# A change to a kernel

A Trainium2 kernel in raw Bass. Each change is traced through the code before it is run; then its result is given, and at the end why.

## The kernel

This version passes the check below. Parts that the changes do not touch are left out, as marked.

~~~python
from contextlib import ExitStack
import concourse.bass as bass
from concourse import mybir
ALU = mybir.AluOpType
ACT = mybir.ActivationFunctionType
AX_X = mybir.AxisListType.X
F32 = mybir.dt.float32
BF16 = mybir.dt.bfloat16
I32 = mybir.dt.int32
P = 128
N = 6250
E = 100000
F = 128
H = 8
D = F // H
NW = -(-N // P)
NP = NW * P
# ... lines 18 to 20 left out
G = 4
NT = -(-(E // P + NW) // (2 * G)) * 2 * G
# ... lines 23 to 25 left out
C_ATTR, C_DST, C_SL, C_ID = 8, 10, 11, 12
# ... lines 27 to 42 left out
def semaphores(nc, stack, names):
    return [stack.enter_context(nc.semaphore(n)) for n in names.split()]
# ... lines 45 to 48 left out
    def enter_context(self, context):
        got = super().enter_context(context)
        self.taken.append(got)
        return got
def wait_count(eng, sem, count):
    if not isinstance(count, int) or count > 0:
        eng.wait_ge(sem, count)
def constants(c):
    nc, k = c.nc, c.stack
    sb = lambda n, s, d: k.enter_context(nc.sbuf_tensor(n, s, d))
    c.iota = sb("iota", [P, P], F32)
    c.iotab = sb("iota_by_tile", [P, P, PG], BF16)
    c.ident = sb("ident", [P, P], F32)
    c.identb = sb("identb", [P, P], BF16)
    c.tri = sb("tri", [P, P], BF16)
    c.ones = sb("ones", [P, P], BF16)
# ... lines 65 to 70 left out
    (s_set, s_lane) = semaphores(nc, c.sems, "const_set lane_number")
# ... lines 72 to 99 left out
            def _(act):
                act.wait_ge(s_lane, 2)
                act.activation(c.mark[:, :], lf[:, :], ACT.Exp, scale=-MARK)
                act.activation(c.unmark[:, :], lf[:, :], ACT.Exp, scale=MARK)
# ... lines 104 to 117 left out
        def _(pool):
            pool.memset(e.ids["src"][tail, LASTE:ET], NW * P).then_inc(s_def, 1)
            pool.memset(e.ids["dst"][tail, LASTE:ET], 0).then_inc(s_def, 1)
            pool.memset(e.attr[tail, LASTE * 2:ET * 2], 0.0).then_inc(e.s_tail, 1)
            pool.memset(e.mask[tail, LASTE * H:ET * H], 0.0).then_inc(e.s_tail, 1)
            pool.wait_ge(s_def, 2)
            pool.wait_ge(e.s_tail, 2)
            pool.memset(c.rfill[:, :, :], 0.0).then_inc(s_zero, 1)
            pool.wait_ge(s_zero, 1)
            pool.memset(c.rfill[:, :, C_SL:C_ID + 1], -1.0).then_inc(s_zero, 1)
            pool.memset(c.fill[:, :], 0.0).then_inc(e.s_tail, 1)
            pool.memset(e.rec[:, :, C_ID + 1:R], 0.0).then_inc(s_rcopy, 1)
        @block.sync
        def _(sp):
            sp.wait_ge(s_def, 2)
            for s in SIDES:
                for to, given in edge_parts(e.ids[s], a[s], 1):
                    sp.dma_start(to, given).then_inc(s_ids, 16)
            sp.wait_ge(e.s_tail, 2)
            for buf, name, n in ((e.attr, "edge_attr_2", 2), (e.mask, "edge_attr_8", H)):
                for to, given in edge_parts(buf, a[name].rearrange("e c -> (e c)"), n):
                    sp.dma_start(to, given).then_inc(e.s_in, 16)
            sp.wait_ge(s_zero, 2)
        @block.vector
        def _(dve):
            dve.wait_ge(s_ids, 64)
            dve.tensor_scalar(e.tmpi[:, :], e.ids["src"][:, :], 7, None, ALU.arith_shift_right).then_inc(s_win, 1)
            dve.wait_ge(s_win, 1)
            dve.tensor_copy(e.hi[:, :], e.tmpi[:, :]).then_inc(s_win, 1)
            dve.wait_ge(s_win, 2)
            dve.tensor_scalar(e.tmpi[:, :], e.ids["src"][:, :], P - 1, None, ALU.bitwise_and).then_inc(s_lane, 1)
            dve.wait_ge(s_lane, 1)
            dve.tensor_copy(e.lane[:, :], e.tmpi[:, :]).then_inc(s_lane, 1)
            dve.tensor_copy(e.rec[:, :, C_SL], e.tmpi[:, :]).then_inc(s_lane, 1)
        @block.scalar
        def _(act):
            act.wait_ge(s_ids, 64)
            act.activation(e.rec[:, :, C_ID], e.ids["src"][:, :], ACT.Copy).then_inc(s_rcopy, 1)
            act.activation(e.rec[:, :, C_DST], e.ids["dst"][:, :], ACT.Copy).then_inc(s_rcopy, 1)
# ... lines 157 to 165 left out
def each_pair(eng, step, lead=0, lag=0):
# ... lines 167 to 179 left out
def count_nodes(c, e):
    nc = c.nc
    s_win, s_lane, s_mm, s_step, s_turn, s_past, s_row, s_cnt, s_pre = semaphores(
        nc, c.sems, "count_windows count_lanes counted base_step ends_turned tile_past tile_windows "
        "node_counts nodes_before")
    s_z, s_f, s_io, s_rec = semaphores(nc, c.sems, "zero_set float_masks tile_iota record_attrs")
    with ExitStack() as t:
        sb = lambda n, s, d: t.enter_context(nc.sbuf_tensor(n, s, d))
# ... lines 188 to 209 left out
            def _(sp):
                for j in range(NT // RF):
                    sp.dma_start(c.rec_dram[:, j * RF * R:(j + 1) * RF * R],
                                 c.rfill[:, :, :].rearrange("p t r -> p (t r)")).then_inc(c.s_rfill, 16)
            @block.gpsimd
            def _(pool):
                pool.memset(zero[:, :], 0.0).then_inc(s_z, 1)
                pool.memset(endc[:, :], 1e9).then_inc(s_z, 1)
                pool.iota(tii[:, :], pattern=[[1, CT], [CT, CHUNKS]], base=0, channel_multiplier=0).then_inc(s_io, 1)
                pool.wait_ge(s_io, 1)
                pool.tensor_copy(tio[:, :], tii[:, :]).then_inc(s_io, 1)
                pool.memset(e.start[:, NW:WC], NOSLOT).then_inc(s_z, 1)
            @block.scalar
            def _(act):
                act.activation(onef[:, :], c.ones[:, :], ACT.Copy).then_inc(s_f, 1)
                act.activation(trif[:, :], c.tri[:, :], ACT.Copy).then_inc(s_f, 1)
                act.wait_ge(e.s_in, 64)
                act.activation(e.rec[:, :, 0:H], e.mask[:, :].rearrange("p (t h) -> p t h", h=H), ACT.Copy).then_inc(s_rec, 1)
                act.activation(e.rec[:, :, C_ATTR:C_ATTR + 2], e.attr[:, :].rearrange("p (t h) -> p t h", h=2),
                               ACT.Copy).then_inc(s_rec, 1)
# ... lines 230 to 292 left out
    (s_turn,) = semaphores(nc, c.sems, "scatter_turn")
    (s_x, s_kout, s_w, s_bias, s_parts, s_mm, s_qv, s_k) = semaphores(
        nc, c.sems, "x_in k_out w_in qkv_bias place_parts qkv_ready qv_read k_read")
    with ExitStack() as t:
        sb = lambda n, s, d: t.enter_context(nc.sbuf_tensor(n, s, d))
# ... lines 298 to 541 left out
RING = 4
def each_group(eng, step, lead=0, lag=0, groups=NG, rings=1):
# ... lines 544 to 550 left out
def group_at(g, r, by, groups=NG):
# ... lines 552 to 561 left out
def load_records(c):
# ... lines 563 to 565 left out
    with ExitStack() as t:
        rows = t.enter_context(nc.sbuf_tensor("lane_rows", [P, LB, P], BF16))
        ps = [t.enter_context(nc.psum_tensor(f"ps_lanes{b}", [P, 1024], BF16)) for b in range(2)]
        with nc.Block() as block:
            @block.sync
            def _(sp):
                for j in range(LB):
                    t0, n = j * P, min(P, NT - j * P)
                    sp.dma_start(c.rec[:, t0:t0 + n, :].rearrange("p t r -> p (t r)"),
                                 c.rec_dram[:, t0 * R:(t0 + n) * R]).then_inc(s_r[j], 16)
                for j in range(LB):
                    t0, n = j * P, min(P, NT - j * P)
                    sp.wait_ge(s_row, j + 1)
                    sp.dma_start(c.lanes_dram[t0:t0 + n, :], rows[0:n, j, :]).then_inc(s_out, 16)
                sp.wait_ge(s_out, 16 * LB)
            @block.vector
            def _(dve):
                for j in range(LB):
                    t0, n = j * P, min(P, NT - j * P)
                    dve.wait_ge(s_r[j], 16)
                    dve.tensor_copy(c.lane[:, t0:t0 + n], c.rec[:, t0:t0 + n, C_SL]).then_inc(s_l, 1)
            @block.tensor
            def _(pe):
                for j in range(LB):
                    t0, n = j * P, min(P, NT - j * P)
                    pe.wait_ge(s_l, j + 1)
                    wait_count(pe, s_row, j - 1)
                    pe.transpose(ps[j % 2][0:n, 0:P], c.lane[:, t0:t0 + n], c.identb[:, :]).then_inc(s_t, 1)
            @block.scalar
            def _(act):
                for j in range(LB):
                    n = min(P, NT - j * P)
                    act.wait_ge(s_t, j + 1)
                    act.activation(rows[0:n, j, :], ps[j % 2][0:n, 0:P], ACT.Copy).then_inc(s_row, 1)
def lanes_of(c, t0, n):
    flat = c.lanes_dram.rearrange("t n -> (t n)")
    return row_vector(flat[bass.ds(t0 * P, n * P)], n * P)
def score(c):
# ... lines 604 to 610 left out
    s_turn, s_init = semaphores(nc, c.sems, "sc_gather_turn sc_init")
# ... lines 612 to 614 left out
    with ExitStack() as t:
        sb = lambda n, s, d: t.enter_context(nc.sbuf_tensor(n, s, d))
# ... lines 617 to 627 left out
        with nc.Block() as block:
            @block.sync
            def _(sp):
                def lanes(g, r):
                    wait_count(sp, s_oht, g - 1)
                    sp.dma_start(lane_rows[:, r % 2, :], lanes_of(c, g * SG, SG)).then_inc(s_lr[r % 2], 16)
                each_group(sp, lanes, rings=2, groups=NS)
# ... lines 635 to 656 left out
            def _(dve):
# ... lines 658 to 669 left out
                flat = dot[:, :, :].rearrange("p k h -> p (k h)")
# ... lines 671 to 700 left out
            def _(act):
                def lines(g, r):
                    if r % 2 == 0:
                        return
                    act.wait_ge(s_line, g + 1)
                    act.activation(c.sc[:, bass.ds((g - 1) * GH, P)], psl[:, 0:P], ACT.Copy).then_inc(s_kept, 2)
                    act.wait_ge(s_idt, g + 1)
                    wait_count(act, s_steps, g - 1)
                    if not (isinstance(g, int) and g == 1):
                        act.activation(c.idt[:, 0:1], c.idt[:, P:P + 1], ACT.Copy).then_inc(s_shift, 2)
                        act.wait_ge(s_shift, g - 1)
                    act.activation(c.idt[:, 1:P + 1], psi[:, 0:P], ACT.Copy).then_inc(s_idk, 2)
                each_group(act, lines, rings=2, groups=NS)
# ... lines 714 to 747 left out
        sb = lambda n, s, d: t.enter_context(nc.sbuf_tensor(n, s, d))
# ... lines 749 to 844 left out
            def _(act):
                for q in range(QUARTERS):
                    qs = slice(q * QL, (q + 1) * QL)
                    act.wait_ge(s_less, q + 1)
                    act.activation(s[:, qs], s[:, qs], ACT.Exp).then_inc(s_exp, 1)
# ... lines 850 to 864 left out
def weigh(c):
# ... lines 866 to 871 left out
    s_turn, s_added, s_pad = semaphores(nc, c.sems, "we_scatter_turn we_sum_free we_padded")
# ... lines 873 to 877 left out
    with ExitStack() as t:
        sb = lambda n, s, d: t.enter_context(nc.sbuf_tensor(n, s, d))
# ... lines 880 to 896 left out
        with nc.Block() as block:
            @block.gpsimd
            def _(pool):
                def scatter(g, r):
                    pool.wait_ge(s_out, g + 1)
                    pool.wait_ge(s_idx, g + 1)
                    pool.sem_inc(s_turn, 1)
                    for k in range(G):
                        wait_count(pool, s_sent[k], 16 * g)
                        pool.sem_inc(s_added, 1)
                        pool.indirect_dma_start(c.acc_dram[k][:, :], bass.IndirectOffsetOnAxis(ap=idx[:, r, k:k + 1], axis=0),
                                                rows[:, r, k, 0:F], None, compute_op=ALU.add).then_inc(s_sent[k], 16)
                each_group(pool, scatter)
                for k in range(G):
                    pool.wait_ge(s_sent[k], 16 * NG)
            @block.vector
            def _(dve):
# ... lines 914 to 924 left out
                def front(g, r):
                    wait_count(dve, s_tr, g - 1)
                    rec = c.rec[:, bass.ds(g * G, G), :]
                    lane_onehot(dve, c, g * G, G, oh[:, r % 2]).then_inc(s_oh, 1)
                    wait_count(dve, s_same, g - RING + 1)
                    dve.tensor_copy(dst[:, r, :], rec[:, :, C_DST]).then_inc(s_dst, 1)
                    wait_count(dve, s_pick, g - RING + 1)
                    dve.tensor_scalar(away[:, r, :], rec[:, :, C_DST], c.trash[:, 0:1], None,
                                      ALU.subtract).then_inc(s_away, 1)
                def alike(g, r):
# ... lines 935 to 937 left out
                    dve.tensor_tensor(same[:, b], psd[:, :].rearrange("p (k e) -> p k e", k=G),
                                      dst[:, r, :].unsqueeze(2).to_broadcast([P, G, P]), ALU.is_equal).then_inc(s_same, 1)
                def weighed(g, r):
# ... lines 941 to 945 left out
                    dve.tensor_tensor(con[:, b, :, 0:F].rearrange("p k (h d) -> p k h d", d=D),
                                      psv[b][:, :].rearrange("p (k h d) -> p k h d", h=H, d=D),
                                      ex.unsqueeze(3).to_broadcast([P, G, H, D]), ALU.mult).then_inc(s_con, 1)
                def test(g, r):
                    b = r % 2
                    dve.wait_ge(s_out, g + 1)
                    dve.scalar_tensor_tensor(out=first[:, b, :], in0=rows[:, r, :, F], scalar=c.unmark[:, 0:1],
                                             in1=c.two[:, :], op0=ALU.mult, op1=ALU.is_lt).then_inc(s_first, 1)
                def choose(g, r):
                    b = r % 2
                    dve.wait_ge(s_first, g + 1)
                    dve.tensor_tensor(pick[:, b, :], first[:, b, :], away[:, r, :], ALU.mult).then_inc(s_pick, 1)
# ... lines 958 to 973 left out
            def _(act):
                def weights(g):
# ... lines 976 to 998 left out
            def _(pe):
                pe.wait_ge(s_pad, 1)
# ... lines 1001 to 1045 left out
BW = 4
BATCHES = NW // BW + 1
CH = 7
def each_batch(eng, step, lead=0, lag=0):
# ... lines 1050 to 1062 left out
    for by, work in works:
# ... lines 1064 to 1067 left out
def row_vector(v, n):
    return v.rearrange("(o n) -> o n", o=1).to_broadcast([P, n])
def bias_rows(pe, ps, one, bias, m):
    pe.matmul(ps[:, 0:m * F].rearrange("p (w f) -> p w f", f=F), one[:, :],
              bias[:, :].unsqueeze(1).to_broadcast([1, m, F]), start=True, stop=False)
def normalise_table(c, name, rows, last):
    nc = c.nc
    (s_eps, s_sum, s_mean, s_cen, s_sq, s_var, s_std, s_rstd, s_norm, s_out) = semaphores(
        nc, c.sems, " ".join(f"{name}_{n}" for n in "eps sum mean centred square var std rstd normed out".split()))
    with ExitStack() as t:
        sb = lambda n, s, d: t.enter_context(nc.sbuf_tensor(name + n, s, d))
# ... lines 1079 to 1086 left out
        with nc.Block() as block:
            @block.gpsimd
            def _(pool):
                pool.memset(eps[:, :], EPS).then_inc(s_eps, 1)
            @block.vector
            def _(dve):
                def subtotal(j, ws):
                    dve.tensor_reduce(total[:, ws], table[:, ws, :], AX_X, ALU.add).then_inc(s_sum, 1)
                def means(j, ws):
                    dve.wait_ge(s_sum, j + 1)
                    dve.tensor_scalar(mean[:, ws], total[:, ws], 1.0 / F, None, ALU.mult).then_inc(s_mean, 1)
                def centre(j, ws):
                    dve.wait_ge(s_mean, j + 1)
                    dve.tensor_tensor(table[:, ws, :], table[:, ws, :],
                                      mean[:, ws].unsqueeze(2).to_broadcast([P, CH, F]), ALU.subtract).then_inc(s_cen, 1)
                def variance(j, ws):
                    dve.wait_ge(s_sq, j + 1)
                    dve.tensor_reduce(var[:, ws], sq[:, j % 2], AX_X, ALU.add).then_inc(s_var, 1)
# ... lines 1105 to 1107 left out
                def scale(j, ws):
                    dve.wait_ge(s_rstd, j + 1)
                    dve.tensor_tensor(table[:, ws, :], table[:, ws, :],
                                      rstd[:, ws].unsqueeze(2).to_broadcast([P, CH, F]), ALU.mult).then_inc(s_norm, 1)
                for j in range(NW // CH + 2):
                    for by, work in ((0, subtotal), (-2, inverse), (0, means), (-2, scale), (0, centre), (-1, variance)):
                        if 0 <= j + by < NW // CH:
                            work(j + by, slice((j + by) * CH, (j + by + 1) * CH))
            @block.scalar
            def _(act):
# ... lines 1118 to 1122 left out
                def deviations(j):
                    ws = slice(j * CH, (j + 1) * CH)
                    act.wait_ge(s_var, j + 1)
                    act.activation(std[:, ws], var[:, ws], ACT.Sqrt, bias=eps[:, 0:1], scale=1.0 / F).then_inc(s_std, 1)
# ... lines 1127 to 1132 left out
            def _(sp):
# ... lines 1134 to 1140 left out
                if last < P:
                    sp.dma_start(rows[(NW - 1) * P:(NW - 1) * P + last, :],
                                 c.work[0:last, (NW - 1) * F:NW * F]).then_inc(s_out, 16)
                    stores += 1
                sp.wait_ge(s_out, 16 * stores)
def middle(c, a):
# ... lines 1147 to 1149 left out
    (s_w, s_set, s_sum, s_tr, s_acc, s_o, s_res, s_tot, s_mean, s_cen, s_sq, s_var, s_std, s_rstd, s_norm, s_xtr, s_x1t,
     s_ab, s_b, s_part, s_rest) = semaphores(nc, c.sems, names)
    s_in = semaphores(nc, c.sems, "mi_in0 mi_in1")
# ... lines 1153 to 1158 stand in the diff
        part = sb("mi_parts", [P, 2, 2, BW * F], F32)
        tot = sb("mi_totals", [P, 2, BW * F], F32)
        accs = sb("mi_accs", [P, 2, BW * P], F32)
# ... lines 1162 to 1168 left out
        rstd = sb("mi_rstds", [P, 2, BW], F32)
        rest = sb("mi_rests", [P, 2, BW * F], F32)
        bt = sb("mi_bts", [P, 2, BW, F], F32)
# ... lines 1172 to 1180 stand in the diff
        psa = [t.enter_context(nc.psum_tensor(f"ps_mi_a{b}", [P, 512], F32)) for b in range(2)]
        psb = [t.enter_context(nc.psum_tensor(f"ps_mi_b{b}", [P, 512], F32)) for b in range(2)]
        size = batch_size
        nodes = lambda g: slice(g * BW * P, g * BW * P + size(g) * P)
        def works(step, *order):
            for by, work in order:
                if 0 <= step + by < BATCHES:
                    work(step + by, (step + by) % 2, size(step + by))
# ... lines 1189 to 1197 stand in the diff
                    pool.wait_ge(s_b, g + 1)
                    pool.dma_start(batch_rows(c.b_dram, g), bt[:, b, 0:m, :]).then_inc(s_bo[b], 16)
                for g in range(BATCHES):
                    store(g, g % 2, size(g))
                for b in range(2):
                    pool.wait_ge(s_bo[b], 16 * len(range(b, BATCHES, 2)))
                    pool.wait_ge(s_xo[b], 16 * len(range(b, BATCHES, 2)))
            @block.sync
            def _(sp):
                def load(g, b, m):
                    wait_count(sp, s_sum, 3 * (g - 1))
# ... lines 1209 to 1227 stand in the diff
                flat = lambda v: v.rearrange("p w f -> p (w f)")
                def sums(g, b, m):
                    n = m * F
                    rows = lambda k: flat(cin[:, b, k])[:, 0:n]
# ... lines 1232 to 1237 left out
                def residual(g, b, m):
# ... lines 1239 to 1243 left out
                    dve.tensor_tensor(flat(y[:, b])[:, 0:n], pso[b][:, 0:n], flat(xr[:, b])[:, 0:n], ALU.add).then_inc(s_res, 1)
                    dve.wait_ge(s_res, g + 1)
                    dve.tensor_reduce(total[:, b, 0:m], y[:, b, 0:m, :], AX_X, ALU.add).then_inc(s_tot, 1)
                    dve.wait_ge(s_tot, g + 1)
                    dve.tensor_scalar(mean[:, b, 0:m], total[:, b, 0:m], 1.0 / F, None, ALU.mult).then_inc(s_mean, 1)
                    dve.wait_ge(s_mean, g + 1)
                    dve.tensor_tensor(y[:, b, 0:m, :], y[:, b, 0:m, :], mean[:, b, 0:m].unsqueeze(2).to_broadcast([P, m, F]),
                                      ALU.subtract).then_inc(s_cen, 1)
                def variance(g, b, m):
                    dve.wait_ge(s_sq, g + 1)
                    dve.tensor_reduce(var[:, b, 0:m], sq[:, 0:m, :], AX_X, ALU.add).then_inc(s_var, 1)
                def scale(g, b, m):
# ... lines 1256 to 1258 left out
                    dve.tensor_tensor(y[:, b, 0:m, :], y[:, b, 0:m, :], rstd[:, b, 0:m].unsqueeze(2).to_broadcast([P, m, F]),
                                      ALU.mult).then_inc(s_norm, 1)
                def first_rest(g, b, m):
                    n = m * F
                    dve.wait_ge(s_part, 3 * g + 1)
                    dve.tensor_tensor(rest[:, 0, 0:n], psa[b][:, 0:n], c.tab[:, 0, nodes(g)], ALU.subtract).then_inc(s_rest, 1)
                def second_rest(g, b, m):
                    n = m * F
# ... lines 1267 to 1278 stand in the diff
                    act.activation(sq[:, 0:m, :], y[:, b, 0:m, :], ACT.Square).then_inc(s_sq, 1)
                def deviations(g, b, m):
                    act.wait_ge(s_var, g + 1)
                    act.activation(std[:, b, 0:m], var[:, b, 0:m], ACT.Sqrt, bias=eps[:, 0:1], scale=1.0 / F).then_inc(s_std, 1)
                def first_part(g, b, m):
                    act.wait_ge(s_ab, g + 1)
                    act.activation(c.tab[:, 0, nodes(g)], psa[b][:, 0:m * F], ACT.Copy).then_inc(s_part, 1)
# ... lines 1286 to 1289 left out
                def later_part(j):
                    def work(g, b, m):
                        act.wait_ge(s_rest, 2 * g + j)
                        act.activation(c.tab[:, j, nodes(g)], rest[:, j - 1, 0:m * F], ACT.Copy).then_inc(s_part, 1)
                    return work
# ... lines 1295 to 1300 left out
                    act.activation(c.x1t[:, nodes(g)], psx[:, 0:m * P], ACT.Copy).then_inc(s_x1t, 1)
                for step in range(-2, BATCHES + 1):
                    works(step, (0, squares), (-1, first_part), (0, deviations), (-1, destination_half), (2, sums_in),
# ... lines 1304 to 1310 stand in the diff
                    for k in range(m):
                        ins = pe.transpose(pst[:, k * P:(k + 1) * P], tot[:, b, k * F:(k + 1) * F], c.ident[:, :])
# ... lines 1313 to 1322 stand in the diff
                    ins.then_inc(s_o, 1)
                def turn_rows(g, b, m):
                    pe.wait_ge(s_norm, g + 1)
                    wait_count(pe, s_x1t, g)
                    for k in range(m):
                        ins = pe.transpose(psx[:, k * P:(k + 1) * P], y[:, b, k, :], c.ident[:, :])
                    ins.then_inc(s_xtr, 1)
                def halves(g, b, m):
# ... lines 1331 to 1398 stand in the diff
             "ed_o ed_f ed_sums ed_added ed_bias")
    (s_w, s_pad, s_ohf, s_tr, s_att, s_oht, s_idx, s_at, s_z, s_h, s_o, s_f, s_sum,
# ... lines 1401 to 1414 stand in the diff
        b2k = sb("b_2_rows", [P, F], BF16)
        lane_rows = sb("ed_lane_rows", [P, 2, 2 * GP], BF16)
        ohf = sb("ed_ohf", [P, RING, G, P], F32)
# ... lines 1418 to 1421 left out
        attr = sb("ed_attrs", [P, RING, P], BF16)
# ... lines 1423 to 1426 left out
        pso = [t.enter_context(nc.psum_tensor(f"ps_ed_o{b}", [P, 512], F32)) for b in range(2)]
        pss = [t.enter_context(nc.psum_tensor(f"ps_ed_s{b}", [P, 512], F32)) for b in range(2)]
        with nc.Block() as block:
            @block.sync
            def _(sp):
                sp.dma_start(w2[:, :], a["eW2"]).then_inc(s_w, 16)
                sp.dma_start(b2[:, :], row_vector(a["eb2"], F)).then_inc(s_w, 16)
                def lanes(g, r):
                    if r % 2 == 0:
                        wait_count(sp, s_oht, g - 2)
                        sp.dma_start(lane_rows[:, r // 2, :], lanes_of(c, g * G, 2 * G)).then_inc(s_lr[r // 2], 16)
# ... lines 1438 to 1444 stand in the diff
                    pool.sem_inc(s_turn, 1)
                    for k in range(G):
                        pool.indirect_dma_start(bg[:, r, k * F:(k + 1) * F], None, c.b_dram[:, :],
                                                bass.IndirectOffsetOnAxis(ap=idx[:, r, k:k + 1], axis=0)
                                                ).then_inc(s_b[r], 16)
                each_group(pool, gather)
            @block.vector
            def _(dve):
                def index(g, r):
                    wait_count(dve, s_b[r], (g - r) * (16 * G // RING))
                    dve.tensor_copy(idx[:, r, :], c.rec[:, bass.ds(g * G, G), C_DST]).then_inc(s_idx, 1)
                def front(g, r):
                    dve.wait_ge(s_lr[r // 2], ring_count(g, r, 16))
                    wait_count(dve, s_z, g - RING + 1)
# ... lines 1459 to 1462 left out
                    dve.tensor_copy(attr[:, r, 0:K].rearrange("p (j x) -> p j x", j=3),
                                    parts[:, bass.ds(g * 6 * G, 6 * G)].unsqueeze(1).to_broadcast([P, 3, 6 * G])
                                    ).then_inc(s_at, 1)
                def by_edges(g, r):
                    wait_count(dve, s_sum, g - RING + 1)
                    dve.tensor_tensor(ohf[:, r], c.iota[:, :].unsqueeze(1).to_broadcast([P, G, P]),
                                      c.lane[:, bass.ds(g * G, G)].unsqueeze(2).to_broadcast([P, G, P]),
# ... lines 1470 to 1477 left out
                def step(g, r):
                    for by, work in ((3, index), (2, front), (0, by_edges), (-3, back)):
                        at, slot, there = group_at(g, r, by)
                        if there:
                            work(at, slot)
                dve.memset(c.vals[:, :], 0.0).then_inc(s_add, 1)
                dve.wait_ge(s_pad, 1)
                dve.wait_ge(s_w, 32)
                n = 0
                for j in range(3):
                    dve.tensor_copy(b2p[:, j, :], b2[:, :]).then_inc(s_bias, 1)
                    n += 1
                    dve.wait_ge(s_bias, n)
                    if j < 2:
                        dve.tensor_tensor(b2[:, :], b2[:, :], b2p[:, j, :], ALU.subtract).then_inc(s_bias, 1)
                        n += 1
                        dve.wait_ge(s_bias, n)
                dve.tensor_scalar(b2k[:, :], b2p[:, 0, :], c.ident[:, 0:1], None, ALU.mult).then_inc(s_bias, 1)
                for j in (1, 2):
                    n += 1
                    dve.wait_ge(s_bias, n)
                    dve.scalar_tensor_tensor(out=b2k[:, :], in0=b2p[:, j, :], scalar=c.ident[:, j:j + 1],
                                             in1=b2k[:, :], op0=ALU.mult, op1=ALU.add).then_inc(s_bias, 1)
                each_group(dve, step, lead=3, lag=3, rings=2)
            @block.scalar
            def _(act):
                def turned(g, r):
                    act.wait_ge(s_tr, g + 1)
                    wait_count(act, s_z, g - 1)
                    act.activation(att[:, r % 2, :], pst[:, 0:P], ACT.Copy).then_inc(s_att, 1)
                def hidden(g, r):
                    act.wait_ge(s_z, g + 1)
# ... lines 1510 to 1523 left out
            def _(pe):
                pe.wait_ge(s_w, 32)
                pe.wait_ge(s_bias, 8)
                def turn(g, r):
                    pe.wait_ge(s_at, g + 1)
                    wait_count(pe, s_att, g)
                    pe.transpose(pst[:, 0:P], attr[:, r, :], c.identb[:, :]).then_inc(s_tr, 1)
                def inputs(g, r):
# ... lines 1532 to 1545 left out
                    ins.then_inc(s_z, 1)
# ... lines 1547 to 1556 left out
                def sums(g, r):
# ... lines 1558 to 1571 left out
def node_mlp(c, a):
    nc = c.nc
    s_w, s_set, s_pre, s_hid, s_o, s_res = semaphores(nc, c.sems, "nm_in nm_set nm_pre nm_hid nm_o nm_res")
    s_x = semaphores(nc, c.sems, "nm_x1_in0 nm_x1_in1")
    with ExitStack() as t:
        sb = lambda n, s, d: t.enter_context(nc.sbuf_tensor(n, s, d))
# ... lines 1578 to 1580 left out
        b1 = sb("b_n1", [P, 1], F32)
        b2 = sb("b_n2", [1, F], F32)
        one = sb("nm_one", [1, P], F32)
# ... lines 1584 to 1586 left out
        pso = [t.enter_context(nc.psum_tensor(f"ps_nm_o{b}", [P, 512], F32)) for b in range(2)]
        with nc.Block() as block:
            @block.gpsimd
            def _(pool):
                pool.memset(one[:, :], 1.0).then_inc(s_set, 1)
            @block.sync
            def _(sp):
                sp.dma_start(wx[:, :], a["nW1"][0:F, :]).then_inc(s_w, 16)
                sp.dma_start(wa[:, :], a["nW1"][F:2 * F, :]).then_inc(s_w, 16)
                sp.dma_start(w2[:, :], a["nW2"]).then_inc(s_w, 16)
                sp.dma_start(b1[:, :], a["nb1"].rearrange("(n o) -> n o", o=1)).then_inc(s_w, 16)
                sp.dma_start(b2[:, :], a["nb2"].rearrange("(o n) -> o n", o=1)).then_inc(s_w, 16)
                def load(g, b):
                    wait_count(sp, s_res, g - 1)
                    sp.dma_start(xr[:, b, 0:batch_size(g), :], batch_rows(c.x1_dram, g)).then_inc(s_x[b], 16)
                each_batch(sp, load)
            @block.tensor
            def _(pe):
                pe.wait_ge(s_w, 80)
                pe.wait_ge(s_set, 1)
# ... lines 1607 to 1621 left out
            def _(act):
                act.wait_ge(s_w, 80)
                def hidden(g, b):
                    n = batch_size(g) * P
                    act.wait_ge(s_pre, g + 1)
                    wait_count(act, s_o, g - 1)
                    act.activation(hid[:, b, 0:n], psh[b][:, 0:n], ACT.Silu, bias=b1[:, 0:1]).then_inc(s_hid, 1)
                each_batch(act, hidden)
            @block.vector
            def _(dve):
                def add(g, b):
                    m = batch_size(g)
                    dve.wait_ge(s_x[b], batch_count(g, b))
                    dve.wait_ge(s_o, g + 1)
                    dve.tensor_tensor(c.work[:, bass.ds(g * BW * F, m * F)], pso[b][:, 0:m * F],
                                      xr[:, b, 0:m, :].rearrange("p w f -> p (w f)"), ALU.add).then_inc(s_res, 1)
                each_batch(dve, add)
def clear_semaphores(c, sems):
    nc = c.nc
    with nc.Block() as block:
        @block.gpsimd
        def _(pool):
            for s in sems:
                pool.sem_clear(s)
def program(nc, a, out):
    with ExitStack() as stack:
        c = Ctx()
        c.nc, c.stack = nc, stack
        dram = lambda n, s: nc.dram_tensor(n, s, F32, kind="Internal").ap()
        c.k_dram = dram("k_rows_dram", [NP, F])
        c.b_dram = dram("b_rows_dram", [NP, F])
        c.x1_dram = dram("x1_rows_dram", [NP, F])
        c.rec_dram = dram("records_dram", [P, NT * R])
        c.lanes_dram = nc.dram_tensor("lanes_dram", [NT, P], BF16, kind="Internal").ap()
# ... lines 1656 to 1659 left out
        sb = lambda st, n, s, d: st.enter_context(nc.sbuf_tensor(n, s, d))
        with Epoch() as c.sems:
            constants(c)
            c.tab = sb(stack, "tab", [P, 3, NP], BF16)
            c.qtab = c.tab[:, :, :].rearrange("p j n -> p (j n)")[:, 0:2 * NP].bitcast(F32)
            c.lane = sb(stack, "lanes", [P, NT], BF16)
            c.rec = sb(stack, "records", [P, NT, R], F32)
            with ExitStack() as values:
                c.vtab = sb(values, "value_tab", [P, NP], F32)
                with ExitStack() as st:
# ... lines 1670 to 1674 left out
                    e.rec = c.rec[:, 0:ET, :]
                    c.rfill = sb(st, "rfill", [P, RF, R], F32)
                    c.fill = sb(st, "zero_rows", [P, ZC * F], F32)
                    with ExitStack() as st2:
                        e.tmpi = sb(st2, "tmp_int", [P, ET], I32)
                        e.attr = sb(st2, "attr_in", [P, ET * 2], F32)
# ... lines 1681 to 1684 left out
                with ExitStack() as st:
                    c.sc = sb(st, "scores", [P, LINE], F32)
                    with ExitStack() as st2:
# ... lines 1688 to 1691 left out
                        score(c)
                        softmax(c)
                    weigh(c)
# ... lines 1695 to 1702 stand in the diff
            normalise_table(c, "norm2", out, LAST)
def kernel(**inputs):
    import numpy as np
# ... lines 1706 to 1721 left out
~~~

## The check

Each version is built for the chip and then run in the instruction-level simulator with its race detector on. The run must end, and the outputs must be finite and agree with the reference within bounds. A version can fail by a data race, a semaphore race, a deadlock, NaN or inf, wrong values, a read of memory that it has not written, or a refusal by the build. The simulator fills memory that was never written with NaN and refuses most reads of bytes that still belong to an earlier tile.

## Change 1, to the kernel above

~~~diff
--- before.py
+++ after.py
@@ -1153,6 +1153,10 @@
     s_x = semaphores(nc, c.sems, "mi_x_in0 mi_x_in1")
     s_bo = semaphores(nc, c.sems, "mi_b_out0 mi_b_out1")
     s_xo = semaphores(nc, c.sems, "mi_x1_out0 mi_x1_out1")
+    s_ap, s_ar, s_wr, s_wz, s_wp, s_sel, s_bias, s_bo_in = semaphores(
+        nc, c.sems, "mi_attr_part mi_attr_rest mi_attr_w mi_attr_w_zeroed mi_attr_w_part mi_attr_select mi_bias mi_bias_in")
+    K = 9 * 2 * G
+    AT = NT // BATCHES
     with ExitStack() as t:
         sb = lambda n, s, d: t.enter_context(nc.sbuf_tensor(n, s, d))
         cin = sb("mi_rows", [P, 2, ACC, BW, F], F32)
@@ -1172,9 +1176,14 @@
         eps = sb("mi_eps", [P, 1], F32)
         wo = sb("w_o", [P, F], F32)
         w1 = sb("w_1", [P, 2 * F], F32)
-        bo = sb("b_o", [1, F], F32)
-        b1 = sb("b_1", [1, F], F32)
-        one = sb("mi_one", [1, P], F32)
+        bo = sb("b_o", [P, F], F32)
+        bop = sb("b_o_parts", [P, 3, F], BF16)
+        bok = sb("b_o_rows", [P, F], BF16)
+        arest = sb("mi_attr_rests", [P, AT, 2], F32)
+        wr = sb("mi_attr_wr", [P, F], F32)
+        wp = sb("mi_attr_wps", [P, 3, F], BF16)
+        pair = sb("mi_attr_pair", [P, K // 2], F32)
+        sel = sb("mi_attr_sels", [P, 3, G], F32)
         pst = t.enter_context(nc.psum_tensor("ps_mi_t", [P, 512], F32))
         psx = t.enter_context(nc.psum_tensor("ps_mi_x", [P, 512], F32))
         pso = [t.enter_context(nc.psum_tensor(f"ps_mi_o{b}", [P, 512], F32)) for b in range(2)]
@@ -1189,9 +1198,14 @@
         with nc.Block() as block:
             @block.gpsimd
             def _(pool):
-                pool.memset(one[:, :], 1.0).then_inc(s_set, 1)
+                pool.memset(wr[:, :], 0.0).then_inc(s_wz, 1)
                 pool.memset(eps[:, :], EPS).then_inc(s_set, 1)
                 pool.memset(xr[:, :, :, :], 0.0).then_inc(s_set, 1)
+                pool.wait_ge(s_wz, 1)
+                for n in range(K // 2):
+                    pool.dma_start(wr[2 * n:2 * n + 2, :], a["eW1"][2 * F:2 * F + 2, :]).then_inc(s_wr, 16)
+                for n in range(3):
+                    pool.dma_start(wr[K + n:K + n + 1, :], a["eb1"].rearrange("(o n) -> o n", o=1)).then_inc(s_wr, 16)
                 def store(g, b, m):
                     pool.wait_ge(s_norm, g + 1)
                     pool.dma_start(batch_rows(c.x1_dram, g), y[:, b, 0:m, :]).then_inc(s_xo[b], 16)
@@ -1209,19 +1223,18 @@
                     for n in range(ACC):
                         sp.dma_start(cin[:, b, n, 0:m, :], batch_rows(c.acc_dram[n], g)).then_inc(s_in[b], 16)
                     if g == 0:
-                        sp.wait_ge(s_set, 3)
+                        sp.wait_ge(s_set, 2)
                     wait_count(sp, s_res, g - 1)
                     if m == BW:
                         sp.dma_start(xr[:, b, :, :], batch_rows(a["x"], g)).then_inc(s_x[b], 16)
                     else:
                         sp.dma_start(xr[0:LAST, b, 0, :], a["x"][N - LAST:N, :]).then_inc(s_x[b], 16)
+                sp.dma_start(bo[:, :], row_vector(a["bo"], F)).then_inc(s_bo_in, 16)
                 for step in range(BATCHES):
                     if step == 1:
                         sp.dma_start(wo[:, :], a["WoT"]).then_inc(s_w, 16)
-                        sp.dma_start(bo[:, :], a["bo"].rearrange("(o n) -> o n", o=1)).then_inc(s_w, 16)
                         sp.dma_start(w1[:, 0:F], a["eW1"][0:F, :]).then_inc(s_w, 16)
                         sp.dma_start(w1[:, F:2 * F], a["eW1"][F:2 * F, :]).then_inc(s_w, 16)
-                        sp.dma_start(b1[:, :], a["eb1"].rearrange("(o n) -> o n", o=1)).then_inc(s_w, 16)
                     works(step, (0, load))
             @block.vector
             def _(dve):
@@ -1267,12 +1280,77 @@
                     dve.wait_ge(s_part, 3 * g + 2)
                     wait_count(dve, s_part, 3 * g)
                     dve.tensor_tensor(rest[:, 1, 0:n], rest[:, 0, 0:n], c.tab[:, 1, nodes(g)], ALU.subtract).then_inc(s_rest, 1)
-                dve.wait_ge(s_set, 3)
+                def bias_of_sums():
+                    dve.wait_ge(s_bo_in, 16)
+                    n = 0
+                    for j in range(3):
+                        dve.tensor_copy(bop[:, j, :], bo[:, :]).then_inc(s_bias, 1)
+                        n += 1
+                        dve.wait_ge(s_bias, n)
+                        if j < 2:
+                            dve.tensor_tensor(bo[:, :], bo[:, :], bop[:, j, :], ALU.subtract).then_inc(s_bias, 1)
+                            n += 1
+                            dve.wait_ge(s_bias, n)
+                    dve.tensor_scalar(bok[:, :], bop[:, 0, :], c.ident[:, 0:1], None, ALU.mult).then_inc(s_bias, 1)
+                    for j in (1, 2):
+                        n += 1
+                        dve.wait_ge(s_bias, n)
+                        dve.scalar_tensor_tensor(out=bok[:, :], in0=bop[:, j, :], scalar=c.ident[:, j:j + 1],
+                                                 in1=bok[:, :], op0=ALU.mult, op1=ALU.add).then_inc(s_bias, 1)
+                flats = arest[:, :, :].rearrange("p (g k) j -> p g (k j)", k=G)
+                def attribute(i):
+                    def work(g, b, m):
+                        view = c.attr_parts[:, g * 6 * AT:(g + 1) * 6 * AT].rearrange(
+                            "p (g i x) -> p g i x", i=3, x=2 * G)[:, :, i, :]
+                        if i == 0:
+                            wait_count(dve, s_ap, 3 * g)
+                            dve.tensor_copy(arest[:, :, :], c.rec[:, g * AT:(g + 1) * AT, C_ATTR:C_ATTR + 2]).then_inc(s_ar, 1)
+                            dve.wait_ge(s_ar, 3 * g + 1)
+                        else:
+                            dve.wait_ge(s_ap, 3 * g + i)
+                            done = c.attr_parts[:, g * 6 * AT:(g + 1) * 6 * AT].rearrange(
+                                "p (g i x) -> p g i x", i=3, x=2 * G)[:, :, i - 1, :]
+                            dve.tensor_tensor(flats, flats, done, ALU.subtract).then_inc(s_ar, 1)
+                            dve.wait_ge(s_ar, 3 * g + i + 1)
+                        dve.tensor_copy(view, flats).then_inc(s_ap, 1)
+                    return work
+                def attribute_weights():
+                    dve.wait_ge(s_wr, 16 * (K // 2 + 3))
+                    for i in range(3):
+                        dve.tensor_copy(wp[:, i, :], wr[:, :]).then_inc(s_wp, 1)
+                        dve.wait_ge(s_wp, 2 * i + 1)
+                        dve.tensor_tensor(wr[:, :], wr[:, :], wp[:, i, :], ALU.subtract).then_inc(s_wp, 1)
+                        dve.wait_ge(s_wp, 2 * i + 2)
+                    dve.tensor_reduce(pair[:, :], c.ident[:, 0:K].rearrange("p (n a) -> p n a", a=2), AX_X,
+                                      ALU.add).then_inc(s_sel, 1)
+                    dve.wait_ge(s_sel, 1)
+                    dve.tensor_reduce(sel[:, :, :], pair[:, :].rearrange("p (j i k) -> p j k i", j=3, i=3), AX_X,
+                                      ALU.add).then_inc(s_sel, 1)
+                    dve.wait_ge(s_sel, 2)
+                    dve.tensor_tensor(sel[:, :, :], sel[:, :, :], c.ident[:, K:K + 3].unsqueeze(2).to_broadcast([P, 3, G]),
+                                      ALU.add).then_inc(s_sel, 1)
+                    dve.wait_ge(s_sel, 3)
+                    n = 3
+                    for k in range(G):
+                        dve.tensor_scalar(c.attr_weights[:, k, :], wp[:, 0, :], sel[:, 0, k:k + 1], None,
+                                          ALU.mult).then_inc(s_sel, 1)
+                        n += 1
+                        for i in (1, 2):
+                            dve.wait_ge(s_sel, n)
+                            dve.scalar_tensor_tensor(out=c.attr_weights[:, k, :], in0=wp[:, i, :], scalar=sel[:, i, k:k + 1],
+                                                     in1=c.attr_weights[:, k, :], op0=ALU.mult, op1=ALU.add).then_inc(s_sel, 1)
+                            n += 1
+                dve.wait_ge(s_set, 2)
                 for step in range(-2, BATCHES + 1):
-                    works(step, (0, residual), (2, sums), (0, variance), (-1, first_rest), (0, scale), (-1, second_rest))
+                    if step == -2:
+                        bias_of_sums()
+                    if step == BATCHES - 4:
+                        attribute_weights()
+                    works(step, (0, residual), (2, sums), (0, attribute(0)), (0, variance), (-1, first_rest), (0, attribute(1)),
+                          (0, scale), (-1, second_rest), (0, attribute(2)))
             @block.scalar
             def _(act):
-                act.wait_ge(s_set, 3)
+                act.wait_ge(s_set, 2)
                 def squares(g, b, m):
                     act.wait_ge(s_cen, g + 1)
                     wait_count(act, s_var, g)
@@ -1304,7 +1382,6 @@
                           (-1, later_part(1)), (0, rows_turned), (-1, later_part(2)))
             @block.tensor
             def _(pe):
-                pe.wait_ge(s_set, 1)
                 def turn(g, b, m):
                     pe.wait_ge(s_sum, 3 * g + 3)
                     wait_count(pe, s_acc, g)
@@ -1313,10 +1390,12 @@
                     ins.then_inc(s_tr, 1)
                 def project(g, b, m):
                     if g == 0:
-                        pe.wait_ge(s_w, 80)
+                        pe.wait_ge(s_w, 48)
+                        pe.wait_ge(s_bias, 8)
                     pe.wait_ge(s_acc, g + 1)
                     wait_count(pe, s_res, g - 1)
-                    bias_rows(pe, pso[b], one, bo, m)
+                    pe.matmul(pso[b][:, 0:m * F].rearrange("p (w f) -> p w f", f=F), c.ones[:, :],
+                              bok[:, :].unsqueeze(1).to_broadcast([P, m, F]), start=True, stop=False)
                     for k in range(m):
                         ins = pe.matmul(pso[b][:, k * F:(k + 1) * F], accs[:, b, k * P:(k + 1) * P], wo[:, :],
                                         start=False, stop=(k == m - 1))
@@ -1331,68 +1410,13 @@
                     pe.wait_ge(s_x1t, g + 1)
                     wait_count(pe, s_rest, 2 * (g - 2) + 1)
                     wait_count(pe, s_b, g - 1)
-                    bias_rows(pe, psa[b], one, b1, m)
                     for k in range(m):
                         x = c.x1t[:, (g * BW + k) * P:(g * BW + k + 1) * P]
-                        pe.matmul(psa[b][:, k * F:(k + 1) * F], x, w1[:, 0:F], start=False, stop=(k == m - 1))
+                        pe.matmul(psa[b][:, k * F:(k + 1) * F], x, w1[:, 0:F], start=True, stop=True)
                         ins = pe.matmul(psb[b][:, k * F:(k + 1) * F], x, w1[:, F:2 * F], start=True, stop=True)
                     ins.then_inc(s_ab, 1)
                 for step in range(-2, BATCHES + 1):
                     works(step, (1, project), (-1, halves), (2, turn), (0, turn_rows))
-def attribute_parts(c, a, parts, weights):
-    nc = c.nc
-    s_w, s_part, s_rest, s_wp, s_sel, s_z = semaphores(nc, c.sems, "ap_w ap_part ap_rest ap_wp ap_sel ap_zeroed")
-    K = 9 * 2 * G
-    with ExitStack() as t:
-        sb = lambda n, s, d: t.enter_context(nc.sbuf_tensor(n, s, d))
-        rest = sb("ap_rests", [P, NT, 2], F32)
-        wr = sb("ap_wr", [P, F], F32)
-        wp = sb("ap_wps", [P, 3, F], BF16)
-        pair = sb("ap_pair", [P, K // 2], F32)
-        sel = sb("ap_sels", [P, 3, G], F32)
-        with nc.Block() as block:
-            @block.gpsimd
-            def _(pool):
-                pool.memset(wr[:, :], 0.0).then_inc(s_z, 1)
-            @block.sync
-            def _(sp):
-                sp.wait_ge(s_z, 1)
-                for n in range(K // 2):
-                    sp.dma_start(wr[2 * n:2 * n + 2, :], a["eW1"][2 * F:2 * F + 2, :]).then_inc(s_w, 16)
-            @block.vector
-            def _(dve):
-                view = lambda i: parts.rearrange("p (g i x) -> p g i x", i=3, x=2 * G)[:, :, i, :]
-                flat = rest[:, :, :].rearrange("p (g k) j -> p g (k j)", k=G)
-                attrs = c.rec[:, :, C_ATTR:C_ATTR + 2]
-                dve.tensor_copy(rest[:, :, :], attrs).then_inc(s_rest, 1)
-                dve.wait_ge(s_rest, 1)
-                for i in range(3):
-                    dve.tensor_copy(view(i), flat).then_inc(s_part, 1)
-                    dve.wait_ge(s_part, i + 1)
-                    if i < 2:
-                        dve.tensor_tensor(flat, flat, view(i), ALU.subtract).then_inc(s_rest, 1)
-                        dve.wait_ge(s_rest, i + 2)
-                dve.wait_ge(s_w, 16 * (K // 2))
-                for i in range(3):
-                    dve.tensor_copy(wp[:, i, :], wr[:, :]).then_inc(s_wp, 1)
-                    dve.wait_ge(s_wp, 2 * i + 1)
-                    dve.tensor_tensor(wr[:, :], wr[:, :], wp[:, i, :], ALU.subtract).then_inc(s_wp, 1)
-                    dve.wait_ge(s_wp, 2 * i + 2)
-                dve.tensor_reduce(pair[:, :], c.ident[:, 0:K].rearrange("p (n a) -> p n a", a=2), AX_X,
-                                  ALU.add).then_inc(s_sel, 1)
-                dve.wait_ge(s_sel, 1)
-                dve.tensor_reduce(sel[:, :, :], pair[:, :].rearrange("p (j i k) -> p j k i", j=3, i=3), AX_X,
-                                  ALU.add).then_inc(s_sel, 1)
-                dve.wait_ge(s_sel, 2)
-                n = 2
-                for k in range(G):
-                    dve.tensor_scalar(weights[:, k, :], wp[:, 0, :], sel[:, 0, k:k + 1], None, ALU.mult).then_inc(s_sel, 1)
-                    n += 1
-                    for i in (1, 2):
-                        dve.wait_ge(s_sel, n)
-                        dve.scalar_tensor_tensor(out=weights[:, k, :], in0=wp[:, i, :], scalar=sel[:, i, k:k + 1],
-                                                 in1=weights[:, k, :], op0=ALU.mult, op1=ALU.add).then_inc(s_sel, 1)
-                        n += 1
 def edges(c, a):
     nc = c.nc
     names = ("ed_weights ed_padded ed_onehot_f ed_turned ed_attr_t ed_onehot_t ed_index ed_attr ed_z ed_h "
@@ -1401,14 +1425,12 @@
      s_add, s_bias) = semaphores(nc, c.sems, names)
     s_lr = semaphores(nc, c.sems, "ed_lanes_in0 ed_lanes_in1")
     s_b = semaphores(nc, c.stack, "ed_b_in0 ed_b_in1 ed_b_in2 ed_b_in3")
-    (s_turn,) = semaphores(nc, c.sems, "ed_gather_turn")
+    s_turn, s_ones = semaphores(nc, c.sems, "ed_gather_turn ed_ones_set")
     K = 9 * 2 * G
     GP = G * P
     with ExitStack() as t:
         sb = lambda n, s, d: t.enter_context(nc.sbuf_tensor(n, s, d))
-        parts = c.work[:, 0:NT * 3].bitcast(BF16)
-        wc = sb("w_attr", [P, G, F], BF16)
-        attribute_parts(c, a, parts, wc)
+        parts, wc = c.attr_parts, c.attr_weights
         w2 = sb("w_2", [P, F], F32)
         b2 = sb("b_2", [P, F], F32)
         b2p = sb("b_2_parts", [P, 3, F], BF16)
@@ -1438,7 +1460,9 @@
                 each_group(sp, lanes, rings=2)
             @block.gpsimd
             def _(pool):
-                pool.memset(attr[:, :, :], 0.0).then_inc(s_pad, 1)
+                pool.memset(attr[:, :, :], 0.0).then_inc(s_ones, 1)
+                pool.wait_ge(s_ones, 1)
+                pool.memset(attr[:, :, K:K + 3], 1.0).then_inc(s_pad, 1)
                 def gather(g, r):
                     pool.wait_ge(s_idx, g + 1)
                     wait_count(pool, s_z, g - RING + 1)
@@ -1695,8 +1719,10 @@
             clear_semaphores(c, c.sems.taken)
         with ExitStack() as c.sems:
             c.x1t = sb(stack, "x1t", [P, NP], F32)
+            c.work = sb(stack, "work", [P, NP], F32)
+            c.attr_parts = c.work[:, 0:NT * 3].bitcast(BF16)
+            c.attr_weights = sb(stack, "attr_weights", [P, G, F], BF16)
             middle(c, a)
-            c.work = sb(stack, "work", [P, NP], F32)
             c.vals = sb(stack, "vals", [P, NP], F32)
             edges(c, a)
             node_mlp(c, a)
~~~

### Trace

1. The diff, hunk by hunk.
   - `middle` gains eight semaphores, `K`, and `AT = NT // BATCHES`.
   - Buffers: `bo` becomes [P, F]. `b1` and `one` go. `bop`, `bok`, `arest`, `wr`, `wp`, `pair` and `sel` come.
   - Pool: memset of `wr`, then 36 + 3 DMAs into it on `s_wr`. `s_set` now ends at 2.
   - Sync: `bo` is loaded first on `s_bo_in`, and `s_w` carries three loads.
   - Vector: `bias_of_sums`, `attribute(0..2)`, `attribute_weights`.
   - Scalar and tensor: `s_set` waits changed or dropped. `project` uses `c.ones` with `bok`. `halves` loses the `b1` bias.
   - `attribute_parts` is removed. `edges` takes `c.attr_parts` and `c.attr_weights`, and sets `attr[:, :, K:K+3]` to 1.
   - `c.work` is allocated before `middle`, and `c.attr_weights` is new.

2. Sizes. NW = 49. E // P + NW = 830, so NT = 832. BATCHES = 49 // 4 + 1 = 13, so AT = 64 with no remainder, which is 16 groups of G = 4. K = 72 and K + 3 = 75 ≤ 128. `c.attr_parts` holds 832 * 3 fp32 = 4992 bf16 columns, and 13 slices of 6 * 64 = 384 make 4992. Every column that `edges` reads is written under that name.

3. Shapes. A slice [P, 384] under `"p (g i x)"`, i = 3, x = 8, has g = 16, so `[:, :, i, :]` is [P, 16, 8]. `flats` from [P, 64, 2] with k = 4 is also [P, 16, 8]. `edges` reads 24 columns from `g * 6 * G`, which is the same layout.

4. Do the attribute counts hold? For g = 0:
   - Part 0: copy to `arest` makes `s_ar` 1, wait 1, copy to the view makes `s_ap` 1.
   - Part 1: wait `s_ap` 1, subtract makes `s_ar` 2, wait `3*0+1+1` = 2, view makes `s_ap` 2.
   - Part 2: wait 2, subtract to 3, wait 3, `s_ap` 3.

   For g = 6, part 0 waits `s_ap` 18 before overwriting `arest`, then `s_ar` 19. For g = 12 it waits 36, and the counts end at 39. The Trainium skill's Vector engine page warns that the DRAIN does not make a same-engine read-after-write safe; each read here follows a wait on its writer. The overwrites of `arest` also wait for the readers.

5. Does every g get its parts? Steps -2 to 12 call `works` with offset 0, so g = 0..12 each run once, with parts 0, 1, 2 in program order on one queue. The lambdas ignore `m`, so the short last batch still covers 64 tiles.

6. `bias_of_sums`. Increments: copy 1, subtract 2, copy 3, subtract 4, copy 5, `tensor_scalar` 6, then waits 6 and 7 before increments 7 and 8. PE's `pe.wait_ge(s_bias, 8)` is the exact total. `bo` is loaded by `row_vector` into all partitions, so row j of `bop[:, j, :]` is the true part. `ident` columns 0..2 leave three nonzero rows in `bok`. `c.ones` sums them into each output partition, giving `bo` once. The operands are both bf16 in SBUF and the output is an fp32 bank of at most 512 columns.

7. Could the dropped PE wait on `s_set` leave something unread-safe? It protected `one`, which is gone. `eps` and `xr` are the two remaining increments. Scalar, vector and sync all wait 2, which needs both memsets.

8. `s_w`: three loads give 48, and `project` waits 48. They are issued at sync step 1. `load(1)` comes after them, and `load(0)` waits only for `s_set` 2, so PE's step -1 wait is met. `bias_of_sums` waits only for the first sync DMA. No cycle appears.

9. `halves`. With `start=True` for each k, does one matmul in the bank spoil another? The Trainium skill's PSUM page says the flag clears bits, not data, over the bank. Nothing accumulates into `psa` later, and columns k*F are disjoint, so the data stays. The waits on `s_rest` and `s_b` are kept.

10. `b1` must therefore come back elsewhere. `wr` is zeroed, `pool.wait_ge(s_wz, 1)` passes, rows 0..71 get the attribute weights in pairs, and rows 72, 73, 74 each get `eb1`. The rows are disjoint. The reader waits `16 * (36 + 3)` = 624, the full total, so no partial DMA completion can meet it.

11. Selection. `pair[p, n]` is 1 for p // 2 = n. `sel[p, j, k]` sums over i the pairs j*12 + i*4 + k. The added operand gives `ident[p, 72 + j]` for every k, so row 72 + j picks part j for all four tiles. Counts: 1, 2, 3 with waits on each, then n = 3. k = 0 makes 4, wait 4, 5, wait 5, 6. k = 3 ends at 15. Each in-place update waits for its predecessor. The last `wr` subtract is also waited, at `s_wp` 6.

12. `attr` in `edges`. Pool clears it, waits `s_ones` 1, then writes 1.0 into 72..74, and only that raises `s_pad`. Vector waits `s_pad` 1 before its groups, and its copy covers `0:K`, so the ones stay in all four ring slots. PE reaches them through `s_at`. After the transpose, rows 72..74 are 1 and meet the `b1` parts. Lines 1532 to 1545, with the product itself, are left out; the full-width clear of both operands agrees with a contraction over all rows. Padding edges gain a finite bias, and `ohf` from lane numbers decides the sums as before.

13. Who else touches `c.work` early? Printed writers are `node_mlp` and `normalise_table`, both after `edges`. The `wc` reader is in a later Block than its writer, as before the change. `rec` is live throughout `middle`.

14. Space. `middle` now carries `work` at 25,088 bytes, `attr_weights` 1,024 and roughly 2.5 KiB of small buffers, while its own peak lacks `vals` at 25,088, which `edges` holds. R and several sizes are left out, so no total can be formed. Counting what is printed, with R taken as 16, gives more than 190,000 bytes against about 212,800. That is some risk, not a finding. Semaphores grow by three net.

15. Weighing. No count, shape or order breaks on the printed lines. The riskiest new access is PE's use of rows 72..74 of the attribute operands, closed by `pool.memset(attr[:, :, K:K + 3], 1.0).then_inc(s_pad, 1)` and the vector wait on `s_pad`. Residual doubt lies in SBUF space and the unprinted product. The forecast is a pass.

Verdict before the run: it passes the check (chance of passing: 85 in 100).

### Result

The version passed the check. It also gave the right result on a Trainium2 chip.

## Why change 1 passed

A near version failed with a semaphore race:

~~~text
SemaphoreRace: SP (I-7150) increments semaphore 221:mi_in from 16 to 32 and is not ordered after DVE (I-7239)'s wait for it >= 16, which can be met by SP (I-7143) (incremented it to 16) and also by this update: on hardware the wait may pass after either.
~~~

From that version to this one:

~~~diff
--- before.py
+++ after.py
@@ -1154,6 +1154,6 @@
     s_bo = semaphores(nc, c.sems, "mi_b_out0 mi_b_out1")
     s_xo = semaphores(nc, c.sems, "mi_x1_out0 mi_x1_out1")
-    s_ap, s_ar, s_wr, s_wz, s_wp, s_sel, s_bias = semaphores(
-        nc, c.sems, "mi_attr_part mi_attr_rest mi_attr_w mi_attr_w_zeroed mi_attr_w_part mi_attr_select mi_bias")
+    s_ap, s_ar, s_wr, s_wz, s_wp, s_sel, s_bias, s_bo_in = semaphores(
+        nc, c.sems, "mi_attr_part mi_attr_rest mi_attr_w mi_attr_w_zeroed mi_attr_w_part mi_attr_select mi_bias mi_bias_in")
     K = 9 * 2 * G
     AT = NT // BATCHES
@@ -1230,5 +1230,5 @@
                     else:
                         sp.dma_start(xr[0:LAST, b, 0, :], a["x"][N - LAST:N, :]).then_inc(s_x[b], 16)
-                sp.dma_start(bo[:, :], row_vector(a["bo"], F)).then_inc(s_w, 16)
+                sp.dma_start(bo[:, :], row_vector(a["bo"], F)).then_inc(s_bo_in, 16)
                 for step in range(BATCHES):
                     if step == 1:
@@ -1282,5 +1282,5 @@
                     dve.tensor_tensor(rest[:, 1, 0:n], rest[:, 0, 0:n], c.tab[:, 1, nodes(g)], ALU.subtract).then_inc(s_rest, 1)
                 def bias_of_sums():
-                    dve.wait_ge(s_w, 16)
+                    dve.wait_ge(s_bo_in, 16)
                     n = 0
                     for j in range(3):
@@ -1391,5 +1391,5 @@
                 def project(g, b, m):
                     if g == 0:
-                        pe.wait_ge(s_w, 64)
+                        pe.wait_ge(s_w, 48)
                         pe.wait_ge(s_bias, 8)
                     pe.wait_ge(s_acc, g + 1)
~~~

The easiest place to break was Vector's early wait for `bo`. Sync issues that load before its step loop, then issues the loads of `wo` and both halves of `w1` on `s_w` at step 1, with nothing ordering them after Vector's wait or after the completion of the `bo` load.

The near version put `bo` on `s_w` too and had `dve.wait_ge(s_w, 16)`. The message reports an SP increment from 16 to 32 on `mi_in` that is not ordered after DVE's wait for at least 16. The names string is not printed, but `s_w` is the only semaphore of the near version whose use the repair changes, so `mi_in` is `s_w`; I-7143 and I-7150 are likely the `bo` and `wo` loads. Either could satisfy the wait, or a mixture of their engine increments could, so `tensor_copy(bop[:, j, :], bo[:, :])` might read `bo` early.

The passing version keeps `bo` alone on `s_bo_in`: one increment of 16, one wait for 16. `s_w` then has three loads, and PE waits 48, its full total, so no subset can meet it.

The rule comes from the message: an intermediate count must not be reachable by a different, unordered update. The Trainium skill's DMA page supports it, since engines finish independently and two DMAs in flight on one semaphore can fill each other's count.

The trace in hindsight. Step 8 came nearest: it counts `s_w` to 48 and places `bo` first, but tests only for a cycle. No step asks whether another load could meet the `bo` wait, and step 15 names the `attr` rows as the riskiest access.

Step 5, "Steps -2 to 12": `range(-2, BATCHES + 1)` runs to 13; g is still 0..12. Step 14, "roughly 2.5 KiB of small buffers": the new ones take 3,520 bytes with the widened `bo` (3,008 without it), which is 1,984 net of the old `bo`, `b1` and `one`.

Step 14's total guesses R and omits unprinted sizes. Step 12 rests on the left-out product and step 13 on the unprinted binding of `table`. The pass settles that space sufficed and the outputs agreed.

To carry over. When a change makes one DMA's data needed earlier than other loads on its semaphore, check whether the new intermediate wait can be met by those other loads; a separate semaphore or a wait for the full total closes it.
